# A change to a kernel

A Trainium2 kernel in Tile for eight cores. Each change is traced through the code before it is run; then its result is given, and at the end why.

## The inputs

From the reference program:

~~~python
kernel_name = 'mk_prb_d1_jaxref_r4_178fbd'
_drawn_inputs = setup_float32
def setup_float32(seed: int=0):
    np.random.seed(seed)
    _w = jnp.asarray
    def _L0_attn_setup():
        import jax, jax.numpy as jnp
        import numpy as np
        B, T, DM = (4, 512, 256)
        H, DK, DV = (16, 64, 64)
        key = jax.random.key(0)
        ks = jax.random.split(key, 6)
        s = 0.02
        x = jax.random.normal(ks[0], (B, T, DM), dtype=jnp.float32)
        Wq = jax.random.normal(ks[1], (H, DM, DK), dtype=jnp.float32) * s
        Wk = jax.random.normal(ks[2], (H, DM, DK), dtype=jnp.float32) * s
        Wv = jax.random.normal(ks[3], (H, DM, DV), dtype=jnp.float32) * s
        Wo = jax.random.normal(ks[4], (H * DV, DM), dtype=jnp.float32) * s
        bo = jnp.zeros((DM,), dtype=jnp.float32)
        return {'x': x, 'Wq': Wq, 'Wk': Wk, 'Wv': Wv, 'Wo': Wo, 'bo': bo}
    _L0_attn_in = _L0_attn_setup()
    def _L0_ffn_setup():
        import jax, jax.numpy as jnp
        import numpy as np
        B, S, D = (2, 512, 256)
        I = 128
        E = 16
        TOP_K = 2
        def _mlp(x, wg, wu, wd):
            return jnp.einsum('bsi,id->bsd', jax.nn.silu(x @ wg) * (x @ wu), wd)
        key = jax.random.key(0)
        ks = jax.random.split(key, 10)
        sc_d = 1.0 / np.sqrt(D)
        sc_i = 1.0 / np.sqrt(I)
        return {'x': jax.random.normal(ks[0], (B, S, D), dtype=jnp.float32), 'gate_w': jax.random.normal(ks[1], (D, E), dtype=jnp.float32) * sc_d, 'gate_b': jnp.zeros((E,), dtype=jnp.float32), 'shared_wg': jax.random.normal(ks[2], (D, I), dtype=jnp.float32) * sc_d, 'shared_wu': jax.random.normal(ks[3], (D, I), dtype=jnp.float32) * sc_d, 'shared_wd': jax.random.normal(ks[4], (I, D), dtype=jnp.float32) * sc_i, 'experts_wg': jax.random.normal(ks[5], (E, D, I), dtype=jnp.float32) * sc_d, 'experts_wu': jax.random.normal(ks[6], (E, D, I), dtype=jnp.float32) * sc_d, 'experts_wd': jax.random.normal(ks[7], (E, I, D), dtype=jnp.float32) * sc_i}
    _L0_ffn_in = _L0_ffn_setup()
    _d = {'L0_attn_x': _L0_attn_in['x'], 'L0_attn_Wq': _L0_attn_in['Wq'], 'L0_attn_Wk': _L0_attn_in['Wk'], 'L0_attn_Wv': _L0_attn_in['Wv'], 'L0_attn_Wo': _L0_attn_in['Wo'], 'L0_attn_bo': _L0_attn_in['bo'], 'L0_ffn_gate_w': _L0_ffn_in['gate_w'], 'L0_ffn_gate_b': _L0_ffn_in['gate_b'], 'L0_ffn_shared_wg': _L0_ffn_in['shared_wg'], 'L0_ffn_shared_wu': _L0_ffn_in['shared_wu'], 'L0_ffn_shared_wd': _L0_ffn_in['shared_wd'], 'L0_ffn_experts_wg': _L0_ffn_in['experts_wg'], 'L0_ffn_experts_wu': _L0_ffn_in['experts_wu'], 'L0_ffn_experts_wd': _L0_ffn_in['experts_wd']}
    _x0 = _d['L0_attn_x']
    _d['L0_attn_x'] = jax.random.normal(jax.random.fold_in(jax.random.key(0), 1), (16, 512, 256), dtype=_x0.dtype)
    del _x0
    return _d
def setup_float32(seed=0):
    import zlib
    import numpy as np
    out = dict(_drawn_inputs(seed))
    spreads = {'L0_attn_bo': (0.0, 0.379), 'L0_ffn_gate_b': (0.0, 0.1)}
    factors = {'L0_attn_Wq': 8.0, 'L0_attn_Wk': 8.0, 'L0_attn_Wv': 5.061, 'L0_attn_Wo': 5.084}
    for name, (base, spread) in spreads.items():
        noise = np.random.default_rng([zlib.crc32(name.encode()), seed]).standard_normal(out[name].shape)
        drawn = base * np.exp(spread * noise) if base else spread * noise
        out[name] = jnp.asarray(drawn.astype(out[name].dtype))
    for name, factor in factors.items():
        out[name] = (out[name] * factor).astype(out[name].dtype)
    return out
def setup_inputs():
    return {k: jnp.asarray(v).astype(jnp.bfloat16) for k, v in setup_float32(0).items()}
~~~

## The kernel

This version passes the check below.

~~~python
import contextlib
from concourse import bass, mybir
from concourse.libnrt import (
    PhysicalAddress,
    get_dma_mask_from_physical,
    logical_to_physical_core_id,
)
BF = mybir.dt.bfloat16
F32 = mybir.dt.float32
U32 = mybir.dt.uint32
I32 = mybir.dt.int32
ACTF = mybir.ActivationFunctionType
ALU = mybir.AluOpType
AX = mybir.AxisListType
ET = mybir.EngineType
_SH = ("core_a", "core_b", "hbm")
def input_shard_spec():
    return {"L0_attn_x": (_SH, None, None)}
def _mask_from(src_logical, dst_logical, node):
    s = logical_to_physical_core_id(src_logical, node, trn_type="TRN2")
    d = logical_to_physical_core_id(dst_logical, node, trn_type="TRN2")
    return get_dma_mask_from_physical(s, d), d
def kernel(tc, ins, outs):
    nc = tc.nc
    x_d = ins["L0_attn_x"]
    out_d = outs[0]
    pid = nc.sync.partition_id()
    NT = 8
    D = 256
    H = 16
    DK = 64
    E = 16
    I = 128
    NLOAD = 1
    RLO, RHI = 1e-30, 1e33
    SHIFT = 24.0
    WLIM = (32.0 * 85.0) ** 2
    NM = 32
    NG = 7
    PIECES = ((0, 2), (2, 2), (4, 1), (5, 1), (6, 1), (7, 1))
    PARTS = [[(slice(0, 128), k)] for k in range(5)] + [[(slice(0, 64), 5), (slice(64, 128), 6)]]
    NS = 7
    with contextlib.ExitStack() as ctx:
        ent = ctx.enter_context
        const = ent(tc.sbuf_pool(name="const", bufs=1))
        big = ent(tc.sbuf_pool(name="big", bufs=1))
        wk = ent(tc.sbuf_pool(name="wk", bufs=2))
        ptp = ent(tc.sbuf_pool(name="ptp", bufs=4))
        ps_g = ent(tc.psum_pool(name="ps_g", bufs=8))
        scr_x = tc.dram_tile([NM * 128, D], BF, name="scr_x")
        scr_y = tc.dram_tile([NM * 128, D], BF, name="scr_y")
        x_sb = big.tile([128, NT, D], BF, name="x_sb")
        for b, j0, n in ((0, 0, 2), (0, 2, 2), (1, 0, 4)):
            nc.sync.dma_start(
                out=x_sb[:, 4 * b + j0 : 4 * b + j0 + n, :],
                in_=x_d[b, j0 * 128 : (j0 + n) * 128, :].rearrange("(j p) d -> p j d", p=128),
            )
        wq = big.tile([128, 2, H, DK], BF, name="wq")
        wkk = big.tile([128, 2, H, DK], BF, name="wkk")
        wv = big.tile([128, H, 2, DK], BF, name="wv")
        def wload(wt, nm, h0, h1, c=None):
            src = ins["L0_attn_" + nm][h0:h1, :, :].rearrange("h (p c) k -> p h c k", p=128)
            if nm == "Wv":
                nc.sync.dma_start(out=wt[:, h0:h1], in_=src)
            else:
                for c in range(2) if c is None else (c,):
                    nc.sync.dma_start(out=wt[:, c, h0:h1], in_=src[:, :, c])
        for c in range(2):
            wload(wkk, "Wk", 0, 8, c)
            wload(wq, "Wq", 0, 8, c)
        gw = const.tile([128, 2, E], BF, name="gw")
        nc.sync.dma_start(out=gw[:], in_=ins["L0_ffn_gate_w"][:, :].rearrange("(p c) e -> p c e", p=128))
        gb = const.tile([128, E], BF, name="gb")
        nc.sync.dma_start(out=gb[:], in_=ins["L0_ffn_gate_b"][None, :].to_broadcast([128, E]))
        wload(wv, "Wv", 0, 8)
        wload(wv, "Wv", 8, 16)
        wload(wkk, "Wk", 8, 16)
        wload(wq, "Wq", 8, 16)
        bo = const.tile([128, D], BF, name="bo")
        nc.sync.dma_start(out=bo[:], in_=ins["L0_attn_bo"][None, :].to_broadcast([128, D]))
        zt = const.tile([128, 2048], BF, name="zt")
        nc.vector.memset(zt[:], 0.0)
        for g in range(4):
            nc.sync.dma_start(out=scr_x[g * 1024 : (g + 1) * 1024, :].rearrange("(p j) d -> p (j d)", p=128), in_=zt[:])
        wg = big.tile([128, E + 1, 2, I], BF, name="wg")
        wu = big.tile([128, E + 1, 2, I], BF, name="wu")
        wd = big.tile([128, E + 1, D], BF, name="wd")
        for h in range(2):
            es = slice(8 * h, 8 * h + 8)
            nc.sync.dma_start(out=wg[:, es], in_=ins["L0_ffn_experts_wg"][es, :, :].rearrange("e (p c) i -> p e c i", p=128))
            nc.sync.dma_start(out=wu[:, es], in_=ins["L0_ffn_experts_wu"][es, :, :].rearrange("e (p c) i -> p e c i", p=128))
        nc.sync.dma_start(out=wg[:, E], in_=ins["L0_ffn_shared_wg"][:, :].rearrange("(p c) i -> p c i", p=128))
        nc.sync.dma_start(out=wu[:, E], in_=ins["L0_ffn_shared_wu"][:, :].rearrange("(p c) i -> p c i", p=128))
        nc.sync.dma_start(out=wd[:, E], in_=ins["L0_ffn_shared_wd"][:, :])
        wo = big.tile([128, 8, D], BF, name="wo")
        xel = []
        def load_wd():
            with tc.issue_after(prev[-1].ins):
                nc.gpsimd.memset(wd[0:1, 0, 0:1], 0.0)
            nc.sync.dma_start(out=wd[:, 0:E], in_=ins["L0_ffn_experts_wd"][:, :, :].rearrange("e i d -> i e d"))
            nc.sync.dma_start(out=scr_y[NG * 512 :, :].rearrange("(p j) d -> p (j d)", p=128), in_=zt[:, 0 : (8 - NG) * 1024])
        def load_wo():
            with tc.issue_after(xel[-1].ins):
                nc.sync.dma_start(out=wo[:], in_=ins["L0_attn_Wo"][:, :].rearrange("(c p) d -> p c d", p=128))
        warm = const.tile([128, 1], F32, name="warm")
        nc.vector.memset(warm[:], 1.0)
        epst = const.tile([128, 1], F32, name="epst")
        nc.vector.memset(epst[:], 1e-5)
        nc.scalar.activation(warm[:], warm[:], ACTF.Sqrt)
        ident = const.tile([128, 128], BF, name="ident")
        nc.gpsimd.memset(ident[:], 0.0)
        nc.gpsimd.affine_select(out=ident[:], in_=ident[:], compare_op=ALU.not_equal, fill=1.0, base=0, pattern=[[-1, 128]], channel_multiplier=1)
        iota16 = const.tile([128, E], F32, name="iota16")
        nc.gpsimd.iota(iota16[:], pattern=[[1, E]], base=0, channel_multiplier=0, allow_small_or_imprecise_dtypes=True)
        kthr = const.tile([128, 8], F32, name="kthr")
        nc.gpsimd.iota(kthr[:], pattern=[[128, 8]], base=0, channel_multiplier=0, allow_small_or_imprecise_dtypes=True)
        iotam = const.tile([128, 1], F32, name="iotam")
        nc.gpsimd.iota(iotam[:], pattern=[[0, 1]], base=0, channel_multiplier=1, allow_small_or_imprecise_dtypes=True)
        ones = const.tile([128, 128], BF, name="ones")
        nc.gpsimd.memset(ones[:], 1.0)
        onef = const.tile([128, E], F32, name="onef")
        nc.gpsimd.memset(onef[:], 1.0)
        tri = const.tile([128, 2, 128], BF, name="tri")
        nc.gpsimd.memset(tri[:], 1.0)
        nc.gpsimd.affine_select(out=tri[:], in_=tri[:], compare_op=ALU.is_ge, fill=0.0, base=0, pattern=[[0, 2], [1, 128]], channel_multiplier=-1)
        ltri = const.tile([128, 128], BF, name="ltri")
        nc.gpsimd.affine_select(out=ltri[:], in_=ones[:], compare_op=ALU.is_gt, fill=0.0, base=0, pattern=[[1, 128]], channel_multiplier=-1)
        vx = big.tile([128, NT, H, DK + 1], BF, name="vx")
        nc.gpsimd.memset(vx[:, :, :, DK : DK + 1], 1.0)
        for _ in range(11):
            wp = ps_g.tile([128, 512], F32, name="wp", tag="g")
            nc.tensor.matmul(wp[:], zt[:, 0:128], zt[:, 0:512])
        st = const.tile([128, NT, 6], F32, name="st")
        mv = const.tile([128, NT, 2], F32, name="mv")
        rstd = const.tile([128, NT], F32, name="rstd")
        nmr = const.tile([128, 1], F32, name="nmr")
        xn = big.tile([128, NT, D], BF, name="xn")
        xnT = big.tile([128, 2, NT * 128], BF, name="xnT")
        def ln(b, stats_after=None, after=None):
            def pin(ins):
                return tc.issue_after(ins) if ins else contextlib.nullcontext()
            for t in range(4 * b, 4 * b + 4):
                with pin(stats_after):
                    nc.vector.bn_stats(st[:, t, :], x_sb[:, t, :])
                    nc.vector.bn_aggr(mv[:, t, :], st[:, t, :])
            sl = slice(4 * b, 4 * b + 4)
            with pin(after):
                nc.scalar.activation(rstd[:, sl], mv[:, sl, 1], ACTF.Sqrt, bias=epst[:])
            nc.vector.reciprocal(rstd[:, sl], rstd[:, sl])
            for t in range(4 * b, 4 * b + 4):
                if t == 3:
                    nc.vector.scalar_tensor_tensor(nmr[:], mv[:, t, 0:1], -1.0, rstd[:, t : t + 1], ALU.mult, ALU.mult)
                    xn3 = nc.scalar.activation(xn[:, t, :], x_sb[:, t, :], ACTF.Identity, scale=rstd[:, t : t + 1], bias=nmr[:])
            for t in range(4 * b, 4 * b + (4 if b else 3)):
                i = nc.vector.tensor_scalar(xn[:, t, :], x_sb[:, t, :], mv[:, t, 0:1], rstd[:, t : t + 1], ALU.subtract, ALU.mult)
            return i if b else (i, xn3)
        def xnt(b):
            made = []
            tps = [ps_g.tile([128, 512], BF, name=f"tp{c}", tag="g") for c in range(2)]
            for j in range(4):
                for c in range(2):
                    nc.tensor.transpose(tps[c][:, j * 128 : (j + 1) * 128], xn[:, 4 * b + j, c::2], ident[:])
            for c in range(2):
                if c or not b:
                    made.append(nc.scalar.copy(xnT[:, c, b * 512 : (b + 1) * 512], tps[c][:]))
                else:
                    made.append(nc.vector.tensor_copy(xnT[:, c, b * 512 : (b + 1) * 512], tps[c][:]))
            return made
        sq = const.tile([128, 512], BF, name="sq")
        wss = const.tile([128, 2, 2], F32, name="wss")
        wsb = const.tile([128, 2, 2], BF, name="wsb")
        wprod = const.tile([128, 2], F32, name="wprod")
        qgate = const.tile([128, 2], F32, name="qgate")
        def weight_ss(hf, on_act, after=None):
            for i, w in enumerate((wkk, wq)):
                ws = w[:, 0, 8 * hf : 8 * hf + 8, :].rearrange("p h k -> p (h k)")
                acc = wss[:, hf, i : i + 1]
                if on_act:
                    nc.scalar.activation(sq[:], ws, ACTF.Square, accum_out=acc)
                else:
                    with tc.issue_after(after):
                        nc.vector.scalar_tensor_tensor(sq[:], ws, 1.0, ws, ALU.mult, ALU.mult, accum_out=acc)
        def q_gate(hf):
            (nc.vector.tensor_copy if hf else nc.scalar.copy)(wsb[:, hf, :], wss[:, hf, :])
            gp = ps_g.tile([128, 2], F32, name="gp", tag="g")
            nc.tensor.matmul(gp[:], ones[:], wsb[:, hf, :])
            (nc.vector.tensor_copy if hf else nc.scalar.copy)(wss[:, hf, :], gp[:])
            nc.vector.tensor_tensor(wprod[:, hf : hf + 1], wss[:, hf, 0:1], wss[:, hf, 1:2], ALU.mult)
            nc.vector.tensor_scalar(qgate[:, hf : hf + 1], wprod[:, hf : hf + 1], WLIM, None, ALU.is_le)
        res = big.tile([128, NT, D], F32, name="res")
        def resid(t):
            nc.gpsimd.tensor_tensor(res[:, t, :], x_sb[:, t, :], xn[:, t, :], ALU.add)
            nc.gpsimd.tensor_tensor(res[:, t, :], res[:, t, :], bo[:], ALU.add)
        sg = const.tile([128, NT, E], F32, name="sg")
        mx = const.tile([128, NT, 8], F32, name="mx")
        ix = const.tile([128, NT, 8], U32, name="ix")
        ixf = const.tile([128, 2, NT], F32, name="ixf")
        sm = const.tile([128, NT], F32, name="sm")
        wtop = const.tile([128, NT, 2], F32, name="wtop")
        oh = const.tile([128, 2, NT, E], F32, name="oh")
        mm = const.tile([128, NT, E], BF, name="mm")
        ce = const.tile([128, E, 8], F32, name="ce")
        cnt = const.tile([128, E], F32, name="cnt")
        endc = const.tile([128, E], F32, name="endc")
        posb = const.tile([128, NT, E], F32, name="posb")
        slf = const.tile([128, 2, NT], F32, name="slf")
        slot = const.tile([128, 2, NT], U32, name="slot")
        te = const.tile([NM, E], F32, name="te")
        tef = const.tile([NM, 1], F32, name="tef")
        teb = const.tile([NM, 1], BF, name="teb")
        tei = const.tile([1, NM], I32, name="tei")
        lastr = []
        def router():
            lg = ps_g.tile([128, NT, E], F32, name="lg", tag="g")
            for t in range(NT):
                if t == 4:
                    vproj(0, 0, 0, latev)
                for c in range(2):
                    nc.tensor.matmul(lg[:, t, :], xnT[:, c, t * 128 : (t + 1) * 128], gw[:, c, :], start=(c == 0), stop=(c == 1))
            nc.vector.tensor_tensor(sg[:], lg[:], gb[:].unsqueeze(1).to_broadcast([128, NT, E]), ALU.add)
            nc.vector.tensor_scalar(sg[:], sg[:], -80.0, None, ALU.max)
            nc.scalar.activation(sg[:], sg[:], ACTF.Exp, scale=-1.0)
            nc.vector.tensor_scalar(sg[:], sg[:], -1.0, -1.0, ALU.mult, ALU.add)
            for t in range(NT):
                nc.vector.max(mx[:, t, :], sg[:, t, :])
                nc.vector.max_index(ix[:, t, :], mx[:, t, :], sg[:, t, :])
            nc.vector.tensor_copy(ixf[:].rearrange("p k t -> p t k"), ix[:, :, 0:2])
            nc.vector.reciprocal(wtop[:], mx[:, :, 0:2])
            nc.vector.tensor_tensor(sm[:], wtop[:, :, 0], wtop[:, :, 1], ALU.add)
            nc.vector.reciprocal(sm[:], sm[:])
            nc.vector.tensor_tensor(wtop[:], wtop[:], sm[:].unsqueeze(2).to_broadcast([128, NT, 2]), ALU.mult)
            nc.vector.tensor_tensor(
                oh[:].rearrange("p k t e -> p (k t) e"),
                iota16[:].unsqueeze(1).to_broadcast([128, 2 * NT, E]),
                ixf[:].rearrange("p k t -> p (k t)").unsqueeze(2).to_broadcast([128, 2 * NT, E]),
                ALU.is_equal,
            )
            nc.vector.tensor_tensor(mm[:], oh[:, 0], oh[:, 1], ALU.add)
        def slots():
            rk = ps_g.tile([128, NT + 1, E], F32, name="rk", tag="g")
            for t in range(NT):
                for u in range(t):
                    nc.tensor.matmul(rk[:, t, :], ones[:], mm[:, u, :], start=(u == 0), stop=False)
                nc.tensor.matmul(rk[:, t, :], ltri[:], mm[:, t, :], start=(t == 0), stop=True)
            for u in range(NT):
                nc.tensor.matmul(rk[:, NT, :], ones[:], mm[:, u, :], start=(u == 0), stop=(u == NT - 1))
            nc.vector.tensor_tensor(ce[:], rk[:, NT, :].unsqueeze(2).to_broadcast([128, E, 8]), kthr[:].unsqueeze(1).to_broadcast([128, E, 8]), ALU.is_gt)
            nc.vector.tensor_reduce(cnt[:], ce[:], axis=AX.X, op=ALU.add)
            nc.vector.tensor_tensor_scan(endc[:], onef[:], cnt[:], 0.0, ALU.mult, ALU.add)
            nc.vector.tensor_tensor(cnt[:], endc[:], cnt[:], ALU.subtract)
            nc.vector.scalar_tensor_tensor(posb[:], cnt[:].unsqueeze(1).to_broadcast([128, NT, E]), 128.0, rk[:, 0:NT, :], ALU.mult, ALU.add)
            nc.vector.tensor_tensor(oh[:], oh[:], posb[:].unsqueeze(1).to_broadcast([128, 2, NT, E]), ALU.mult)
            nc.vector.tensor_reduce(slf[:], oh[:], axis=AX.X, op=ALU.add)
            lastr.append(nc.vector.tensor_copy(slot[:], slf[:]))
            nc.vector.tensor_scalar(te[:], endc[0:NM, :], iotam[0:NM, 0:1], None, ALU.is_le)
            nc.vector.tensor_reduce(tef[:], te[:], axis=AX.X, op=ALU.add)
            nc.vector.tensor_copy(teb[:], tef[:])
        def tile_experts():
            tp = ps_g.tile([1, NM], F32, name="tep", tag="g")
            nc.tensor.matmul(tp[:], teb[:], ident[0:NM, 0:NM])
            lastr.append(nc.vector.tensor_scalar(tei[:], tp[:], float(E - 1), float(2 * I), ALU.min, ALU.mult))
        prev = []
        def scatter(t):
            for k in range(2):
                i = nc.gpsimd.indirect_dma_start(
                    out=scr_x[:, :],
                    out_offset=bass.IndirectOffsetOnAxis(ap=slot[:, k, t : t + 1], axis=0),
                    in_=xn[:, t, :],
                    in_offset=None,
                )
                for q in prev:
                    tc.declare_no_dep(i.ins, q.ins, reason="rows of two scatters are distinct slots")
                prev.append(i)
        ctxT = big.tile([128, 8, NT * 128], BF, name="ctxT")
        gath = [big.tile([128, 8, n, D], BF, name=f"gath{k}") for k, (t0, n) in enumerate(PIECES)]
        def mine(t):
            for k, (t0, n) in enumerate(PIECES):
                if t0 <= t < t0 + n:
                    return gath[k][:, 0, t - t0, :]
        def vproj(b, j, hf, late=None):
            t = 4 * b + j
            vp = ps_g.tile([128, 512], F32, name="vp", tag="g")
            for c in range(2):
                nc.tensor.matmul(vp[:], xnT[:, c, t * 128 : (t + 1) * 128], wv[:, hf * 8 : hf * 8 + 8, c, :], start=(c == 0), stop=(c == 1))
            def copy():
                nc.scalar.copy(vx[:, t, hf * 8 : hf * 8 + 8, 0:DK], vp[:].rearrange("p (h k) -> p h k", k=DK))
            if late is None:
                copy()
            else:
                late.append(copy)
        def qkproj(b, qd, k, kT, qT, late=None):
            bs = slice(b * 512, (b + 1) * 512)
            p = 2 * qd + k
            gate = qgate[:, qd // 2 : qd // 2 + 1]
            for dst, w in ((kT, wkk), (qT, wq)):
                pp = ps_g.tile([128, 512], F32, name="pp", tag="g")
                for c in range(2):
                    nc.tensor.matmul(pp[:], w[:, c, 2 * p : 2 * p + 2, :], xnT[:, c, bs], start=(c == 0), stop=(c == 1))
                on_act = (dst is kT and (qd < 2 if b == 0 else True)) or (b == 0 and qd == 0 and k) or (b == 1 and qd == 3)
                def copy(dst=dst, pp=pp, is_q=dst is qT, on_act=on_act):
                    if is_q and on_act:
                        nc.scalar.activation(dst[:, k, :], pp[:], ACTF.Copy, scale=gate)
                    elif is_q:
                        nc.vector.tensor_scalar(dst[:, k, :], pp[:], gate, None, ALU.mult)
                    elif on_act:
                        nc.scalar.copy(dst[:, k, :], pp[:])
                    else:
                        nc.vector.tensor_copy(dst[:, k, :], pp[:])
                if late is not None:
                    late.append(copy)
                else:
                    copy()
        def scores(kT, qT, k, i, out_ap_of, q0):
            for hh in range(2):
                pr = slice(64 * hh, 64 * hh + 64)
                nc.tensor.matmul(out_ap_of(hh), kT[pr, k, i * 128 : (i + 1) * 128], qT[pr, k, q0:512])
        def mask(pt, o, on_dve):
            blk = pt[:, :, o : o + 128]
            if on_dve:
                nc.vector.tensor_tensor(blk, blk, tri[:], ALU.mult)
            else:
                nc.gpsimd.affine_select(out=blk, in_=blk, compare_op=ALU.is_ge, fill=0.0, base=0, pattern=[[0, 2], [1, 128]], channel_multiplier=-1)
        def sc_ab(kT, qT, k, pts, on_dve):
            sA = [ps_g.tile([128, 512], F32, name=f"sA{hh}", tag="g") for hh in range(2)]
            scores(kT, qT, k, 0, lambda hh: sA[hh][:], 0)
            sB = [ps_g.tile([128, 512], F32, name=f"sB{hh}", tag="g") for hh in range(2)]
            scores(kT, qT, k, 1, lambda hh: sB[hh][:, 0:384], 128)
            scores(kT, qT, k, 3, lambda hh: sB[hh][:, 384:512], 384)
            pA = ptp.tile([128, 2, 512], BF, name="pA")
            for hh in range(2):
                nc.scalar.activation(pA[:, hh, :], sA[hh][:], ACTF.Exp, scale=0.125, bias=-SHIFT)
            mask(pA, 0, on_dve)
            pB = ptp.tile([128, 2, 512], BF, name="pB")
            for hh in range(2):
                nc.scalar.activation(pB[:, hh, :], sB[hh][:], ACTF.Exp, scale=0.125, bias=-SHIFT)
            for o in (0, 384):
                mask(pB, o, on_dve)
            pts[k, 0] = (pA, 0)
            pts[k, 1] = (pB, -128)
            pts[k, 3] = (pB, 0)
        def sc_c(kT, qT, pts, on_dve):
            sC = [ps_g.tile([128, 512], F32, name=f"sC{hh}", tag="g") for hh in range(2)]
            for k in range(2):
                scores(kT, qT, k, 2, lambda hh: sC[hh][:, k * 256 : k * 256 + 256], 256)
            pC = ptp.tile([128, 2, 512], BF, name="pC")
            for hh in range(2):
                nc.scalar.activation(pC[:, hh, :], sC[hh][:], ACTF.Exp, scale=0.125, bias=-SHIFT)
            for o in (0, 256):
                mask(pC, o, on_dve)
            pts[0, 2] = (pC, -256)
            pts[1, 2] = (pC, 0)
        rcall = const.tile([128, 8, 4, 4], F32, name="rcall")
        def pv(b, qd, pts, j, cs):
            rc = rcall[:, 4 * b + qd, j, :]
            cp = ps_g.tile([128, 4, DK + 1], F32, name="cp", tag="g")
            for k in range(2):
                for hh in range(2):
                    for i in range(j + 1):
                        pt, off = pts[k, i]
                        nc.tensor.matmul(
                            cp[:, 2 * k + hh, :],
                            pt[:, hh, off + j * 128 : off + (j + 1) * 128],
                            vx[:, 4 * b + i, 2 * (2 * qd + k) + hh, :],
                            start=(i == 0),
                            stop=(i == j),
                        )
            nc.vector.reciprocal(rc, cp[:, :, DK])
            return nc.vector.tensor_tensor(cs[:, j], cp[:, :, 0:DK], rc.unsqueeze(2).to_broadcast([128, 4, DK]), ALU.mult)
        def ctrans_j(b, qd, cs, j):
            t = 4 * b + j
            ct = ps_g.tile([128, 2, 128], BF, name="ctj", tag="g")
            for k in range(2):
                nc.tensor.transpose(ct[:, k, :], cs[:, j, 2 * k : 2 * k + 2, :], ident[:])
            nc.scalar.copy(ctxT[:, 2 * qd : 2 * qd + 2, t * 128 : (t + 1) * 128], ct[:])
        def ctrans(b, qd, cs):
            ct = ps_g.tile([128, 2, 4, 128], BF, name="ct", tag="g")
            for k in range(2):
                for j in range(4):
                    nc.tensor.transpose(ct[:, k, j, :], cs[:, j, 2 * k : 2 * k + 2, :], ident[:])
            nc.vector.tensor_copy(ctxT[:, 2 * qd : 2 * qd + 2, b * 512 : (b + 1) * 512], ct[:].rearrange("p k j q -> p k (j q)"))
        hTs = big.tile([128, NT * 128], BF, name="hTs")
        def glu(gp, up, dst, n):
            th = wk.tile([128, n], F32, name=f"th{n}")
            nc.scalar.activation(th[:], gp, ACTF.Tanh, scale=0.5)
            hg = wk.tile([128, n], F32, name=f"hg{n}")
            nc.vector.scalar_tensor_tensor(hg[:], th[:], 1.0, gp, ALU.add, ALU.mult)
            nc.vector.scalar_tensor_tensor(dst, hg[:], 0.5, up, ALU.mult, ALU.mult)
        def shared(b):
            bs = slice(b * 512, (b + 1) * 512)
            for h in range(2):
                hs = slice(b * 512 + h * 256, b * 512 + h * 256 + 256)
                gu = ps_g.tile([128, 2, 256], F32, name="gu", tag="g")
                for w, k in ((wg, 0), (wu, 1)):
                    for c in range(2):
                        nc.tensor.matmul(gu[:, k, :], w[:, E, c, :], xnT[:, c, hs], start=(c == 0), stop=(c == 1))
                glu(gu[:, 0, :], gu[:, 1, :], hTs[:, hs], 256)
        evs = []
        def load_experts():
            for h in range(NLOAD):
                n = NM // NLOAD
                _, vals = nc.values_load_multi_w_load_instructions(
                    tei[0:1, h * n : (h + 1) * n], engines=[ET.PE], min_val=0, max_val=(E - 1) * 2 * I,
                    skip_runtime_bounds_check_because="a count clamped to 15, times 256, when written",
                )
                evs.extend(vals)
        def moe_steps(g):
            st = {}
            def load():
                xe = wk.tile([128, 4, D], BF, name="xe", bufs=3)
                xel.append(nc.sync.dma_start(out=xe[:], in_=scr_x[g * 512 : (g + 1) * 512, :].rearrange("(j p) d -> p j d", p=128)))
                tp = ps_g.tile([128, 2, 512], BF, name="xt", tag="g")
                for c in range(2):
                    for j in range(4):
                        nc.tensor.transpose(tp[:, c, j * 128 : (j + 1) * 128], xe[:, j, c::2], ident[:])
                xeT = wk.tile([128, 2, 512], BF, name="xeT")
                nc.vector.tensor_copy(xeT[:], tp[:])
                st["xeT"] = xeT
            def gate(m):
                xeT = st["xeT"]
                gu = ps_g.tile([128, 2, 2 * I], F32, name="gu", tag="g")
                for w, k in ((wg, 0), (wu, 1)):
                    wf = w[:, :, :, :].rearrange("p e c i -> p (e c i)")
                    for u in range(2):
                        j = 2 * m + u
                        for c in range(2):
                            nc.tensor.matmul(gu[:, k, u * I : (u + 1) * I], wf[:, bass.ds(evs[4 * g + j] + c * I, I)], xeT[:, c, j * I : (j + 1) * I], start=(c == 0), stop=(c == 1))
                hT = wk.tile([128, 2 * I], BF, name="hT", bufs=6)
                glu(gu[:, 0, :], gu[:, 1, :], hT[:], 2 * I)
                st["hT", m] = hT
            def down(m):
                if m == 0:
                    ysb = wk.tile([128, 4, D], BF, name="ysb")
                    st["ysb"] = ysb
                ysb = st["ysb"]
                wdf = wd[:, :, :].rearrange("p e d -> p (e d)")
                yp = ps_g.tile([128, 2, D], F32, name="yp", tag="g")
                for u in range(2):
                    nc.tensor.matmul(yp[:, u, :], st["hT", m][:, u * I : (u + 1) * I], wdf[:, bass.ds(evs[4 * g + 2 * m + u], D)])
                nc.scalar.copy(ysb[:, 2 * m : 2 * m + 2, :], yp[:])
                if m == 1:
                    nc.sync.dma_start(out=scr_y[g * 512 : (g + 1) * 512, :].rearrange("(j p) d -> p j d", p=128), in_=ysb[:])
            return {"L": load, "G0": lambda: gate(0), "G1": lambda: gate(1), "D0": lambda: down(0), "D1": lambda: down(1)}
        ygs = {}
        def combine(t):
            yg = wk.tile([128, 2, D], BF, name="yg", bufs=8)
            ygs[t] = yg
            for k in range(2):
                nc.gpsimd.indirect_dma_start(
                    out=yg[:, k, :],
                    out_offset=None,
                    in_=scr_y[:, :],
                    in_offset=bass.IndirectOffsetOnAxis(ap=slot[:, k, t : t + 1], axis=0),
                )
        def weigh(t, after=None):
            with tc.issue_after(after) if after else contextlib.nullcontext():
                for k in range(2):
                    nc.vector.scalar_tensor_tensor(res[:, t, :], ygs[t][:, k, :], wtop[:, t, k : k + 1], res[:, t, :], ALU.mult, ALU.add)
        def outp(t):
            ts = slice(t * 128, (t + 1) * 128)
            op = ps_g.tile([128, D], F32, name="op", tag="g")
            nc.tensor.matmul(op[:], hTs[:, ts], wd[:, E, :], start=True, stop=False)
            for p in range(8):
                nc.tensor.matmul(op[:], ctxT[:, p, ts], wo[:, p, :], start=False, stop=(p == 7))
            nc.vector.tensor_tensor(mine(t), op[:], res[:, t, :], ALU.add)
        ops = {}
        def outp_a(t):
            ts = slice(t * 128, (t + 1) * 128)
            op = ps_g.tile([128, D], F32, name="opp", tag="g")
            ops[t] = op[:]
            nc.tensor.matmul(ops[t], hTs[:, ts], wd[:, E, :], start=True, stop=False)
            for p in range(6):
                nc.tensor.matmul(ops[t], ctxT[:, p, ts], wo[:, p, :], start=False, stop=False)
        def outp_b(t, after=None):
            ts = slice(t * 128, (t + 1) * 128)
            for p in (6, 7):
                nc.tensor.matmul(ops[t], ctxT[:, p, ts], wo[:, p, :], start=False, stop=(p == 7))
            with tc.issue_after(after) if after else contextlib.nullcontext():
                nc.vector.tensor_tensor(mine(t), ops[t], res[:, t, :], ALU.add)
        okf = const.tile([128, 128], F32, name="okf")
        okc = const.tile([128, 1], F32, name="okc")
        okb = const.tile([128, 1], BF, name="okb")
        flg = const.tile([128, 4], F32, name="flg")
        fa = const.tile([128, 8, 4], F32, name="fa")
        bad = const.tile([1, 1], I32, name="bad")
        badf = const.tile([1, 1], F32, name="badf")
        def in_range(a, b):
            r = rcall[:].rearrange("p a j h -> p (a j h)")[:, a:b]
            nc.vector.tensor_scalar(okf[:, a:b], r, RLO, None, ALU.is_gt)
            nc.vector.scalar_tensor_tensor(okf[:, a:b], r, RHI, okf[:, a:b], ALU.is_lt, ALU.mult)
        def count_range():
            nc.vector.tensor_reduce(okc[:], okf[:], axis=AX.X, op=ALU.add)
            nc.vector.tensor_copy(okb[:], okc[:])
        def share_flag(cc):
            nc.vector.tensor_scalar(flg[:, 1:3], qgate[:], 0.5, None, ALU.is_lt)
            nc.vector.tensor_scalar(flg[:, 3:4], endc[:, E - 1 : E], 4.0 * NG, None, ALU.is_gt)
            fp = ps_g.tile([128, 1], F32, name="fp", tag="g")
            nc.tensor.matmul(fp[:], ones[:], okb[:])
            nc.vector.tensor_scalar(flg[:, 0:1], fp[:], 128.0 * 128.0 - 0.5, None, ALU.is_lt)
            cc.remote_dma_broadcast_einops(fa[:], flg[:], remote_sem=cc.sems[NS], repeat="R p f -> S p R f")
            cc.wait_inc(cc.sems[NS], 16, acquire=[fa[:]])
        def exact():
            vxf = vx[:].rearrange("p t h k -> p (t h) k")
            ctf = ctxT[:].rearrange("p a q -> p (a q)")
            with tc.For_i(0, 2, 1) as b, tc.For_i(0, 8, 1) as p:
                kT = wk.tile([128, 2, 512], BF, name="kT")
                qT = wk.tile([128, 2, 512], BF, name="qT")
                for dst, w in ((kT, wkk), (qT, wq)):
                    pp = ps_g.tile([128, 512], F32, name="pp", tag="g")
                    for c in range(2):
                        wf = w[:, c].rearrange("p h k -> p (h k)")
                        nc.tensor.matmul(pp[:], wf[:, bass.ds(p * 128, 128)], xnT[:, c, bass.ds(b * 512, 512)], start=(c == 0), stop=(c == 1))
                    nc.vector.tensor_copy(dst[:, 0, :], pp[:])
                for j in range(4):
                    n = (j + 1) * 128
                    cx = wk.tile([128, 2, DK], BF, name="cx", bufs=1)
                    for hh in range(2):
                        pr = slice(64 * hh, 64 * hh + 64)
                        sp = ps_g.tile([128, 512], F32, name="sp", tag="g")
                        nc.tensor.matmul(sp[:, 0:n], qT[pr, 0, j * 128 : n], kT[pr, 0, 0:n])
                        sf = wk.tile([128, 512], F32, name="sf", bufs=1)
                        nc.vector.tensor_copy(sf[:, 0:n], sp[:, 0:n])
                        dg = sf[:, j * 128 : n]
                        nc.gpsimd.affine_select(out=dg, in_=dg, compare_op=ALU.is_ge, fill=-3.0e38, base=0, pattern=[[-1, 128]], channel_multiplier=1)
                        sm1 = wk.tile([128, 3], F32, name="sm1", bufs=1)
                        nc.vector.tensor_reduce(sm1[:, 0:1], sf[:, 0:n], axis=AX.X, op=ALU.max)
                        nc.vector.tensor_scalar(sm1[:, 0:1], sm1[:, 0:1], -0.125, None, ALU.mult)
                        pb = ptp.tile([128, 2, 512], BF, name="pA")
                        nc.scalar.activation(pb[:, 0, 0:n], sf[:, 0:n], ACTF.Exp, scale=0.125, bias=sm1[:, 0:1], accum_out=sm1[:, 1:2])
                        nc.vector.reciprocal(sm1[:, 2:3], sm1[:, 1:2])
                        tp = ps_g.tile([128, 512], BF, name="ptt", tag="g")
                        for i in range(j + 1):
                            nc.tensor.transpose(tp[:, i * 128 : (i + 1) * 128], pb[:, 0, i * 128 : (i + 1) * 128], ident[:])
                        nc.vector.tensor_copy(pb[:, 1, 0:n], tp[:, 0:n])
                        cp = ps_g.tile([128, DK], F32, name="cpx", tag="g")
                        for i in range(j + 1):
                            nc.tensor.matmul(cp[:], pb[:, 1, i * 128 : (i + 1) * 128], vxf[:, bass.ds(b * 64 + p * 2 + (16 * i + hh), 1), 0:DK], start=(i == 0), stop=(i == j))
                        nc.vector.tensor_scalar(cx[:, hh, :], cp[:], sm1[:, 2:3], None, ALU.mult)
                    ct = ps_g.tile([128, 128], BF, name="ctx", tag="g")
                    nc.tensor.transpose(ct[:], cx[:].rearrange("p h k -> p (h k)"), ident[:])
                    nc.vector.tensor_copy(ctf[:, bass.ds(p * 1024 + b * 512 + j * 128, 128)], ct[:])
            with tc.For_i(0, NT, 1) as t:
                op = ps_g.tile([128, D], F32, name="op", tag="g")
                nc.tensor.matmul(op[:], hTs[:, bass.ds(t * 128, 128)], wd[:, E, :], start=True, stop=False)
                for q in range(8):
                    nc.tensor.matmul(op[:], ctf[:, bass.ds(t * 128 + q * 1024, 128)], wo[:, q, :], start=False, stop=(q == 7))
                rt = res[:].rearrange("p t d -> p (t d)")[:, bass.ds(t * D, D)]
                nc.vector.tensor_tensor(rt, op[:], rt, ALU.add)
            for t in range(NT):
                nc.vector.tensor_copy(mine(t), res[:, t, :])
        def redo():
            nc.vector.tensor_reduce(badf[:], fa[0:1].rearrange("p r f -> p (r f)"), axis=AX.X, op=ALU.max)
            nc.vector.tensor_copy(bad[:], badf[:])
            flag = nc.values_load(bad[:], min_val=0, max_val=1, skip_runtime_bounds_check_because="a maximum of comparison results")
            with tc.If(flag == 1):
                for g in range(NG, 8):
                    steps = moe_steps(g)
                    for ph in ("L", "G0", "G1", "D0", "D1"):
                        steps[ph]()
                for t in range(NT):
                    resid(t)
                    combine(t)
                    weigh(t)
                exact()
                with tc.collective(replica_groups=[list(range(8))], shared_outs=[g[:] for g in gath], sems=NS) as cc:
                    send(cc, range(len(PIECES)))
                    for k in range(len(PIECES)):
                        gstore(k)
        def send(cc, ks):
            for arm in tc.SwitchCoreId([ET.Pool], n=256):
                rank = arm.logical % 8
                base = arm.logical - rank
                if rank:
                    mask, dphys = _mask_from(arm.logical, base, arm.node_id_4)
                    pa = PhysicalAddress.from_phys(dphys, node_id=arm.node_id_4)
                    for k, rows, sem in [(k,) + p for k in ks for p in PARTS[k]]:
                        cc.remote_dma(
                            gath[k][rows, rank],
                            gath[k][rows, 0],
                            remote_sem=cc.sems[sem],
                            pid=pa.pnc,
                            routing_id=pa.rid,
                            dma_engine_mask=mask,
                        )
                else:
                    if 0 in ks:
                        cc.wait_entry_barrier(synchronizes=[g[:] for g in gath])
                    tot = 0
                    for r in range(1, 8):
                        tot += bin(_mask_from(base + r, base, arm.node_id_4)[0]).count("1")
                    for k, rows, sem in [(k,) + p for k in ks for p in PARTS[k]]:
                        cc.wait_inc(cc.sems[sem], tot, acquire=[gath[k][rows, 1:8]])
        def gstore(k):
            t0, n = PIECES[k]
            for t in range(t0, t0 + n):
                b, j = t // 4, t % 4
                for rows, _ in PARTS[k]:
                    dst = out_d[b::2, j * 128 + rows.start : j * 128 + rows.stop, :].rearrange("r p d -> p r d")
                    nc.sync.dma_start(out=dst, in_=gath[k][rows, :, t - t0, :], cond=pid == 0, cond_hint=False)
        with tc.collective(replica_groups=[list(range(8))], shared_outs=[g[:] for g in gath] + [fa[:]], sems=NS + 1) as cc, tc.manual_schedule(engines={ET.PE}):
            units = [(b, qd) for b in range(2) for qd in range(4)]
            kq = {}
            live = {}
            def ship(*ks):
                send(cc, ks)
                for k in ks:
                    gstore(k)
            def proj(n, k, late=None):
                b, qd = units[n]
                if n not in kq:
                    kT = wk.tile([128, 2, 512], BF, name="kT")
                    qT = wk.tile([128, 2, 512], BF, name="qT")
                    kq[n] = (kT, qT)
                qkproj(b, qd, k, *kq[n], late)
            def S(n, i):
                live.setdefault(n, {})
                if i < 2:
                    sc_ab(*kq[n], i, live[n], n not in (3, 4, 7))
                else:
                    sc_c(*kq[n], live[n], n not in (3, 4, 7))
            css = {}
            def P(n, j):
                b, qd = units[n]
                if j == 0:
                    cs = wk.tile([128, 4, 4, DK], BF, name="cs")
                    css[n] = cs
                norm = pv(b, qd, live[n], j, css[n])
                if n == 5:
                    weigh(j, norm.ins)
                elif n == 6 and j == 3:
                    weigh(4, norm.ins)
                elif n == 7 and j < 3:
                    weigh(5 + j, norm.ins)
                return norm
            def C(n):
                ctrans(*units[n], css[n])
            mo = [moe_steps(g) for g in range(NG)]
            flat = []
            for r in range(NG + 3):
                for ph, lag in (("D0", 3), ("L", 0), ("G0", 1), ("D1", 3), ("G1", 1)):
                    g = r - lag
                    if 0 <= g < NG:
                        flat.append(mo[g][ph])
                        if ph == "L" and g == 2:
                            flat.append(load_wo)
            V = lambda b, j, hf: (lambda: vproj(b, j, hf))
            v0 = [V(0, j, hf) for j in range(4) for hf in range(2)]
            v1 = [V(1, j, hf) for j in range(4) for hf in range(2)]
            SC = lambda t: (lambda: scatter(t))
            CB = lambda t: (lambda: combine(t))
            OA = lambda t: (lambda: outp(t))
            NOP = lambda: None
            RS = lambda t: (lambda: resid(t))
            SH = lambda b: (lambda: shared(b))
            fill = {
                0: v0[1:5] + [slots] + v0[5:8] + [tile_experts, lambda: weight_ss(1, False, lastr[1].ins), SC(0), SC(1), SC(2), load_wd],
                1: [lambda: q_gate(1)] + v1[0:2] + [SC(3), SC(4)] + v1[2:4] + [SC(5), SH(0)],
                2: v1[4:5] + [SH(1)] + v1[5:6] + [SC(6)] + v1[6:8] + [SC(7)] + [RS(t) for t in range(8)],
                3: [load_experts, NOP, NOP, NOP] + flat[0:18],
                4: flat[18:],
                5: [CB(0), CB(1), CB(2), CB(3)],
                6: [CB(4), CB(5), CB(6), CB(7), NOP, NOP, NOP, NOP, OA(0), OA(1), lambda: ship(0)],
                7: [OA(2), NOP, NOP, OA(3), lambda: ship(1), NOP],
            }
            x0, xn3 = ln(0)
            weight_ss(0, True)
            first = xnt(0)
            q_gate(0)
            late0, late1 = [], []
            proj(0, 0, late0)
            x1 = ln(1, x0.ins, first[1].ins)
            with tc.issue_after(first[1].ins):
                load = nc.scalar.activation(warm[:], rstd[:, 4:5], ACTF.Exp)
            with tc.issue_after(load.ins):
                late0[0]()
            proj(0, 1, late1)
            second = xnt(1)
            with tc.issue_after(second[0].ins):
                late0[1]()
            with tc.issue_after(second[1].ins):
                for copy in late1:
                    copy()
            latev = []
            router()
            for n in range(8):
                mains = [lambda n=n: S(n, 0)]
                if n:
                    mains += [lambda n=n, j=j: P(n - 1, j) for j in (0, 1)]
                if n + 1 < 8:
                    mains.append(lambda n=n: proj(n + 1, 0))
                mains.append(lambda n=n: S(n, 1))
                if n:
                    mains += [lambda n=n, j=j: P(n - 1, j) for j in (2, 3)]
                if n + 1 < 8:
                    mains.append(lambda n=n: proj(n + 1, 1))
                mains.append(lambda n=n: S(n, 2))
                if n:
                    mains.append(lambda n=n: C(n - 1))
                fl = fill[n]
                done = 0
                for i, m in enumerate(mains):
                    m()
                    if n == 0 and i == 0:
                        for copy in latev:
                            copy()
                    upto = len(fl) * (i + 1) // len(mains)
                    for f in fl[done:upto]:
                        f()
                    done = upto
            CJ = lambda j: ctrans_j(1, 3, css[7], j)
            for j in range(4):
                norm = P(7, j)
                if j:
                    outp_b(3 + j, norm.ins)
                    ship(1 + j)
                outp_a(4 + j)
                if j == 3:
                    in_range(0, 124)
                CJ(j)
            with tc.issue_after(norm.ins):
                in_range(124, 128)
                count_range()
            outp_b(7)
            ship(5)
            share_flag(cc)
        redo()
~~~

## The check

Each version is built for the chip and then run in the instruction-level simulator with its race detector on. The run must end, and the outputs must be finite and agree with the reference within bounds. A version can fail by a data race, a semaphore race, a deadlock, NaN or inf, wrong values, a read of memory that it has not written, or a refusal by the build. The simulator fills memory that was never written with NaN and refuses most reads of bytes that still belong to an earlier tile. Tile gives a tile its slot at its first write; tiles of one tag take their slots in the order in which the code first writes them, while other ready work may be reordered; a deadlock over slots is found when the kernel is built.

## Change 1, to the kernel above

~~~diff
--- before.py
+++ after.py
@@ -653,7 +653,7 @@
             SH = lambda b: (lambda: shared(b))
             fill = {
                 0: v0[1:5] + [slots] + v0[5:8] + [tile_experts, lambda: weight_ss(1, False, lastr[1].ins), SC(0), SC(1), SC(2), load_wd],
-                1: [lambda: q_gate(1)] + v1[0:2] + [SC(3), SC(4)] + v1[2:4] + [SC(5), SH(0)],
+                1: v1[0:1] + [lambda: q_gate(1)] + v1[1:2] + [SC(3), SC(4)] + v1[2:4] + [SC(5), SH(0)],
                 2: v1[4:5] + [SH(1)] + v1[5:6] + [SC(6)] + v1[6:8] + [SC(7)] + [RS(t) for t in range(8)],
                 3: [load_experts, NOP, NOP, NOP] + flat[0:18],
                 4: flat[18:],
~~~

### Trace

1. The diff has one hunk, the list `fill[1]`.
   - Before: `[q_gate(1)] + v1[0:2] + ...`. After: `v1[0:1] + [q_gate(1)] + v1[1:2] + ...`.
   - The length stays 2+1+2+2+1+1 = 9 entries.
   - Touched: the order of first writes of two tiles of PSUM tag "g" (`vp` of `vproj(1, 0, 0)` and `gp`), the PE order, and the time at which `wsb[:, 1]`, `wss[:, 1]`, `wprod[:, 1]` and `qgate[:, 1]` are written. No shape, index or semaphore number changes.

2. Where do the entries land? For n = 1, `mains` is S(1,0), P(0,0), P(0,1), proj(2,0), S(1,1), P(0,2), P(0,3), proj(2,1), S(1,2), C(0): ten entries. `upto = len(fl) * (i + 1) // len(mains)` gives 0, 1, 2, 3, 4, 5, 6, 7, 8, 9.
   - i = 0: none.
   - i = 1, after P(0,0): formerly `q_gate(1)`, now `vproj(1,0,0)`.
   - i = 2, after P(0,1): formerly `vproj(1,0,0)`, now `q_gate(1)`.
   - i = 3, after proj(2,0): `vproj(1,0,1)` in both.
   - i = 9: `shared(0)` in both.
   So the two entries swap places across P(0,1), and all later entries keep theirs.

3. Does a reader of `qgate[:, 1:2]` now come before its writer in the code? `gate = qgate[:, qd // 2 : qd // 2 + 1]`.
   - Unit 1 has qd = 1, so proj(1,*) in n = 0 reads column 0, written by `q_gate(0)` before the loop.
   - Unit 2 has qd = 2, so proj(2,0) is the first reader of column 1. It is main i = 3, and a main runs before the fills of its own index. `q_gate(1)` is a fill of i = 2, hence traced just before it.
   The margin shrinks to nothing between them, but the write still comes first. Since dependencies follow the traced order, the q copy, `nc.vector.tensor_scalar(dst[:, k, :], pp[:], gate, None, ALU.mult)`, depends on `is_le` into `qgate`. Both are VectorE. The Trainium skill's VectorE page warns that its drain does not make such a pointer-scalar read safe; Tile supplies the wait from the tracked dependency.

4. Are the inputs of `q_gate(1)` written by then? `weight_ss(1, False, lastr[1].ins)` is index 9 of the 14 entries of `fill[0]`. There `upto` is 2, 5, 8, 11, 14, so it runs at i = 3 of n = 0, right after `tile_experts` (index 8), which appends `lastr[1]`. `accum_out=acc` writes `wss[:, 1, 0:1]` and `wss[:, 1, 1:2]`. All of this precedes n = 1. The later overwrite of `wss[:, hf, :]` from `gp` follows the copy to `wsb` within the same function. This closes.

5. Is `vproj(1,0,0)` ready earlier? It reads `xnT[:, c, 512:640]`, written by `xnt(1)` before `router()`, and `wv[:, 0:8]`, loaded at the start. It writes `vx[:, 4, 0:8, 0:DK]`. P(0,1) reads `vx` tokens 0 and 1 with heads 0 to 3, so the swap does not touch its data. The first reader of token 4 is P(4,0), in n = 5.

6. Can the swapped slots close a cycle? PE is in program order under `manual_schedule`. From S(1,0), the "g" tiles run sA0, sA1, sB0, sB1, cp, vp, cp, gp, pp, pp, vp.
   - Counting back eight in a simple rotation, `vp` (sixth) follows `tep`, and `gp` (eighth) follows sC1 of S(0,2). `tep` is freed by the VectorE write of `tei`; sC1 by a ScalarE Exp.
   - Neither reader needs `gp`, `vp` or a later matmul. `tei` needs only `tep`.
   - The matmul into `gp` waits for `wsb`, from VectorE after `weight_ss(1)`, which waits for `tei`, itself fed by an earlier PE matmul.
   - `gp` is freed by a VectorE copy; `vp` by `nc.scalar.copy`, independent of `q_gate`.
   - The second `cp` is freed by `reciprocal` and the multiply, which need only P(0,1).
   - The two `pp` of proj(2,0) are freed on VectorE; the q copy needs `qgate`, whose producer, on VectorE, is fed by the matmul into `gp`, which is earlier on PE.
   Every edge points back in program order, so no cycle appears.

7. Does the accumulation state suffer? `gp` is one matmul with its default flags, in its own tile, and both `vp` matmuls use `start=(c == 0)`. Two live PSUM tiles do not share a bank, so no open group loses its bits. The `cp` group of P(0,1) is complete before `gp` is issued.

8. Do later users of `qgate` move? proj(2,1), proj(3,*), proj(6,*), proj(7,*) and `share_flag` come after. The values are unchanged, since the same `wss` data enters the same operations. SBUF and PSUM totals do not change.

9. Weighing: no fault was found. The riskiest access is the read of `qgate[:, 1:2]` by proj(2,0), now directly behind its writer; `upto` = 2 at i = 2 closes it, because it places `q_gate(1)` before main i = 3. Slot order was the other doubt, and its edges all point back. The forecast is a pass.

Verdict before the run: it passes the check (chance of passing: 95 in 100).

### Result

The version passed the check.

## Why change 1 passed

A near version read memory that it had not written, or went out of bounds:

~~~text
concourse.bass_interp.WorkerFailure: Worker process crashed during simulation: 1 (exit code 1), 2 (exit code 1), 3 (exit code 1), 4 (exit code 1), 5 (exit code 1), 6 (exit code 1), 7 (exit code 1), 8 (exit code 1)
Worker 1 raised RuntimeError: Attempt to read data for sbuf tensor qgate_214 (id: 39) accessed memory that's uninitialized
(The other workers' errors are in this exception's `raised`, and on stderr.)
~~~

From that version to this one:

~~~diff
--- before.py
+++ after.py
@@ -654,5 +654,5 @@
             fill = {
                 0: v0[1:5] + [slots] + v0[5:8] + [tile_experts, lambda: weight_ss(1, False, lastr[1].ins), SC(0), SC(1), SC(2), load_wd],
-                1: v1[0:2] + [lambda: q_gate(1)] + [SC(3), SC(4)] + v1[2:4] + [SC(5), SH(0)],
+                1: v1[0:1] + [lambda: q_gate(1)] + v1[1:2] + [SC(3), SC(4)] + v1[2:4] + [SC(5), SH(0)],
                 2: v1[4:5] + [SH(1)] + v1[5:6] + [SC(6)] + v1[6:8] + [SC(7)] + [RS(t) for t in range(8)],
                 3: [load_experts, NOP, NOP, NOP] + flat[0:18],
~~~

The weak point is the first read of `qgate[:, 1:2]`. The q copy of unit 2, `nc.vector.tensor_scalar(dst[:, k, :], pp[:], gate, None, ALU.mult)`, takes it as a scalar, because `gate = qgate[:, qd // 2 : qd // 2 + 1]` with qd = 2.

Nine fills over ten mains give `upto` 0, 1, 2, 3, and so on. In this version `lambda: q_gate(1)` is the second fill, so it is traced after P(0,1), at i = 2. `proj(2, 0)` is main 3 and comes next. The write therefore precedes the read in the code, and Tile's dependency carries a wait.

In the near version `v1[0:2] + [lambda: q_gate(1)]` makes it the third fill. It is then traced at i = 3, after `proj(2, 0)`, because `m()` runs before the fills of its own index. The read is traced before any write of column 1, so nothing makes it wait for `is_le`. The message names `qgate_214` as uninitialized; it does not name the reading instruction, but in the near version the q copy of `proj(2, 0)` is the only reader of `qgate` that is traced before the writer of its column.

The deciding rule is the loop order in the code, together with Tile tracking dependencies in traced order.

The trace in hindsight. Steps 2 and 3 decided it: they place `q_gate(1)` just before `proj(2, 0)`. The recount agrees: nine entries, ten mains, `upto` 2 at i = 2, and 14 entries over five mains giving 2, 5, 8, 11, 14 for n = 0. In step 6, the eighth tile back from `vp` is `tep` and from `gp` is sC1, as stated. That step rests on "in a simple rotation", an assumption about how slots are reused; the passing build settles that no deadlock over slots arises. The run also settles the doubt about reading `qgate` early in the simulator. The wait behind the pointer-scalar read on a chip is argued from Tile, not run.

To carry over. When an entry moves in a list that is spread over main steps, recompute which main each entry follows and check that the first reader of what it writes is traced after it; here one place later would have been too late.
